# A change to a kernel

A Trainium2 kernel in Tile for eight cores. Each change is traced through the code before it is run; then its result is given, and at the end why.

## The inputs

From the reference program:

~~~python
kernel_name = 'mk_prb_d2_jaxref_r8_932597'
~~~

The reference program's inputs, by name, type and shape, before any split over the cores:

~~~text
L0_attn_x: bfloat16 [2, 1024, 512]
L0_attn_Wq: bfloat16 [512, 512]
L0_attn_bq: bfloat16 [512]
L0_attn_Wk: bfloat16 [512, 16]
L0_attn_bk: bfloat16 [16]
L0_attn_Wv: bfloat16 [512, 16]
L0_attn_bv: bfloat16 [16]
L0_attn_Wo: bfloat16 [512, 512]
L0_attn_bo: bfloat16 [512]
L0_ffn_w_gate_up: bfloat16 [2752, 512]
L0_ffn_w_down: bfloat16 [512, 1376]
L1_attn_Wq: bfloat16 [512, 512]
L1_attn_Wk: bfloat16 [512, 128]
L1_attn_Wv: bfloat16 [512, 128]
L1_attn_Wo: bfloat16 [512, 512]
L1_ffn_W_base: bfloat16 [512, 512]
L1_ffn_b_base: bfloat16 [512]
L1_ffn_W_router: bfloat16 [8, 512]
L1_ffn_lora_A: bfloat16 [8, 16, 512]
L1_ffn_lora_B: bfloat16 [8, 512, 16]
~~~

## The kernel

This version passes the check below. Parts that the changes do not touch are left out, as marked.

~~~python
import numpy as np
from concourse import bass, mybir
BF = mybir.dt.bfloat16
F32 = mybir.dt.float32
U32 = mybir.dt.uint32
ACT = mybir.ActivationFunctionType
OP = mybir.AluOpType
EPS = 1e-5
WGU = 4 * 344
WMI = 4 * 81
WDN = 12 * 64
WLB = 64
WTOT = WGU + WMI + WDN + WLB
OM = WGU
OD = WGU + WMI
OL = WGU + WMI + WDN
KV0 = 256 + 34
KV1 = 128 + 136
def input_shard_spec():
    s = ("core_a", "core_b", "hbm")
    return {
        "L0_ffn_w_gate_up": (s, None),
        "L0_ffn_w_down": (s, None),
        "L1_ffn_W_base": (s, None),
        "L1_ffn_W_router": (s, None),
        "L1_ffn_lora_A": (s, None, None),
        "L1_ffn_lora_B": (None, s, None),
    }
def _rope_tables():
    inv = 1.0 / 10000.0 ** (np.arange(0, 16, 2, dtype=np.float32) / np.float32(16))
    ang = np.arange(1024, dtype=np.float32)[:, None] * inv[None, :].astype(np.float32)
    cos, sin = np.cos(ang).astype(np.float32), np.sin(ang).astype(np.float32)
    r = np.arange(128)
    pair = (r % 16) // 2
    c = cos[:, pair].T
    s = sin[:, pair].T * np.where(r % 2 == 0, 1.0, -1.0)[:, None]
    both = np.stack([c, s]).astype(np.float32)
    return np.ascontiguousarray(both.reshape(2, 128, 8, 128).transpose(2, 1, 0, 3))
def _perm():
    p = np.zeros((128, 128), np.float32)
    r = np.arange(128)
    p[r, r ^ 1] = 1.0
    return p
def _fallback_tables():
    q = 128.0 * np.arange(8, dtype=np.float32)[:, None, None] + np.arange(128, dtype=np.float32)[None, :, None]
    rel = q - 128.0 * np.arange(8, dtype=np.float32)[None, None, :]
    return np.ascontiguousarray(rel), np.tile(np.arange(128, dtype=np.float32), (128, 1))
def _core_table():
    t = np.zeros((8, 128, 8), np.float32)
    r = np.arange(128)
    for pid in range(8):
        j = pid % 4
        for k in range(1, 4):
            t[pid, :, k - 1] = 1.0 if (j + k) % 4 > j else 0.0
            t[pid, :, k + 2] = 1.0 - t[pid, 0, k - 1]
        t[pid, :, 6] = (r // 16) % 2 == 0
        t[pid, :, 7] = (r // 16) % 2 == 1
    return t
def kernel(tc, ins, outs):
# ... lines 60 to 64 left out
    with ExitStack() as es:
# ... lines 66 to 71 left out
        psM = es.enter_context(tc.psum_pool(name="psM", bufs=2))
        def T(name, shape, dt=BF):
            return pool.tile(list(shape), dt, name=name)
# ... lines 75 to 95 left out
        def bcast(k, dst, src):
            cc.remote_dma_broadcast_einops(dst, src, remote_sem=sems[k], repeat="R p f -> S p R f")
            cc.wait_inc(sems[k], 16, acquire=[dst])
# ... lines 99 to 104 left out
        es.enter_context(tc.manual_schedule())
        inv = T("inv", [128, 256])
        nc.vector.memset(inv[:], 1.0 / 128.0)
        warm = T("warm", [128, 512])
        nc.vector.memset(warm[:], 0.5)
        wps = psS3.tile([128, 1536], F32, name="s3")
        for n in range(11):
            nc.tensor.matmul(wps[:, 512 * (n % 3) : 512 * (n % 3) + 512], lhsT=inv[:, 0:128], rhs=warm[:], start=True, stop=True)
        xs = [T("xB", [128, 512]), T("xA", [128, 512])]
        for c in range(2):
            nc.sync.dma_start(out=xs[c][:], in_=x[bass.ds(offs[c], 128), :])
        def ld(name, shape, src, eng=None, dt=BF):
            t = T(name, shape, dt)
            (eng or nc.sync).dma_start(out=t[:], in_=src)
            return t
        def row(name, src, n, eng=None):
            return ld(name, [128, n], src[:].unsqueeze(0).to_broadcast([128, n]), eng)
# ... lines 122 to 174 left out
        nc.gpsimd.affine_select(
            out=ident[:], in_=ident[:], pattern=[[-1, 128]], compare_op=OP.not_equal, fill=1.0, base=0, channel_multiplier=1
        )
        tri = T("tri", [128, 512])
        nc.gpsimd.memset(tri[:], 0.0)
        nc.gpsimd.affine_select(
            out=tri[:].rearrange("p (c n) -> p c n", n=128), in_=tri[:].rearrange("p (c n) -> p c n", n=128),
            pattern=[[0, 4], [1, 128]], compare_op=OP.is_ge, fill=-1.0e30, base=0, channel_multiplier=-1,
        )
        pv = nc.vector.partition_id()
# ... lines 185 to 202 left out
        def misc(shape, dt=F32):
            return psM.tile(shape, dt, name="misc")
        def ln_stats(src):
            st = work.tile([128, 6], F32, name="bnst")
            nc.vector.bn_stats(st[:], src)
            mv = work.tile([128, 2], F32, name="bnmv")
            nc.vector.bn_aggr(mv[:], st[:])
            ve = work.tile([128, 1], F32, name="bnve")
            nc.vector.tensor_scalar(out=ve[:], in0=mv[:, 1:2], scalar1=EPS, scalar2=None, op0=OP.add)
            rs = work.tile([128, 1], F32, name="bnrs")
            nc.gpsimd.tensor_tensor(out=rs[:], in0=ve[:], in1=mhalf[:], op=OP.pow)
            return mv, rs
        def ln_apply(src, mr):
            xn = work.tile([128, 512], BF, name="xn")
            nc.vector.tensor_scalar(
                out=xn[:], in0=src, scalar1=mr[0][:, 0:1], scalar2=mr[1][:, 0:1], op0=OP.subtract, op1=OP.mult
            )
            return xn
        def ln_T(xn, tp):
            for k in range(4):
                nc.tensor.transpose(tp[:, k, :], xn[:, 128 * k : 128 * k + 128], ident[:])
        xnT = T("xnT", [128, 4, 2, 128])
        Q0 = [T("Q0B", [128, 2, 4, 128]), T("Q0A", [128, 2, 4, 128])]
        kvp = psA.tile([128, 512], F32, name="acc")
        def k0():
            xa = [xnT[:, k].rearrange("p c n -> p (c n)") for k in range(4)]
            for k in range(4):
                nc.tensor.matmul(kvp[:, 0:256], lhsT=wkr[:, k], rhs=xa[k], start=(k == 0), stop=False)
            nc.tensor.matmul(kvp[:, 0:256], lhsT=bkr[:], rhs=inv[:], start=False, stop=True)
        def v0():
            for c in range(2):
                for k in range(4):
                    nc.tensor.matmul(
                        kvp[:, 256 + 16 * c : 272 + 16 * c], lhsT=xnT[:, k, c], rhs=wv[:, k], start=(k == 0), stop=False,
                        skip_group_check=True,
                    )
                nc.tensor.matmul(
                    kvp[:, 256 + 16 * c : 272 + 16 * c], lhsT=inv[:, 0:128], rhs=bv[:], start=False, stop=True, skip_group_check=True
                )
            nc.vector.tensor_copy(kvs0[:, 0:256], kvp[:, 0:256])
# ... lines 243 to 245 left out
        def q0_mm(c, qp, ct, o=0):
            for k in range(4):
                nc.tensor.matmul(qp[:, ct - o, :], lhsT=wq[:, k, 128 * ct : 128 * ct + 128], rhs=xnT[:, k, c], start=(k == 0), stop=False)
            nc.tensor.matmul(qp[:, ct - o, :], lhsT=bq[:, 128 * ct : 128 * ct + 128], rhs=inv[:, 0:128], start=False, stop=True)
        def q0_ev(c, qp):
            for a in range(2):
                nc.vector.tensor_scalar(
                    out=Q0[c][:, a], in0=qp[:], scalar1=ctab[:, 6 + a : 7 + a], scalar2=None, op0=OP.mult
                )
# ... lines 255 to 260 left out
        gps = [psS3.tile([128, 688], BF, name="s3"), psS2.tile([128, 688], BF, name="s2")]
        def wt_gu(kk):
            tp = gps[kk][:].rearrange("p (a b) -> p a b", a=2)
            for kl in range(2):
                k = 2 * kk + kl
                for t, sz in ((0, 128), (1, 128), (2, 88)):
                    nc.tensor.transpose(
                        tp[:, kl, 128 * t : 128 * t + sz], st_gu[0:sz, t, 128 * k : 128 * k + 128], ident[0:sz, 0:sz]
                    )
            nc.scalar.activation(wsend[:, 688 * kk : 688 * kk + 688], gps[kk][:], ACT.Copy)
        def wt_m():
            tp = misc([128, 4, 82], BF)
            for k in range(4):
                nc.tensor.transpose(tp[:, k, 0:81], st_m[:, 128 * k : 128 * k + 128], ident[0:81, 0:81])
            nc.vector.tensor_copy(wsendm[:, 0:WMI].rearrange("p (k c) -> p k c", k=4), tp[:, :, 0:81])
        def wt_dn():
            box = {}
            def part(h):
                if h == 0:
                    box["tp"] = misc([128, 4, 3, 64], BF)
                tp = box["tp"]
                for r in (2 * h, 2 * h + 1):
                    for t, sz in ((0, 128), (1, 128), (2, 88)):
                        i0 = 344 * r + 128 * t
                        nc.tensor.transpose(tp[0:sz, r, t, :], st_dn[:, i0 : i0 + sz], ident[0:64, 0:64])
                if h == 1:
                    dst = wsendd[:].rearrange("p (r t c) -> p r t c", r=4, t=3)
                    nc.vector.tensor_scalar(out=dst[:, :, 0:2, :], in0=tp[:, :, 0:2, :], scalar1=0.5, scalar2=None, op0=OP.mult)
                    nc.vector.tensor_scalar(out=dst[0:88, :, 2, :], in0=tp[0:88, :, 2, :], scalar1=0.5, scalar2=None, op0=OP.mult)
                    bcast(8, every_d[:], wsendd[:])
            return [lambda: part(0), lambda: part(1)]
        def wt_lb():
            tp = misc([128, 64], BF)
            nc.tensor.transpose(tp[:], st_lb[:].rearrange("p e r -> p (e r)"), ident[0:64, 0:64])
            nc.vector.tensor_copy(wsendm[:, WMI : WMI + WLB], tp[:])
            bcast(9, every_m[:], wsendm[:])
        mrB = ln_stats(xs[0][:])
        mrA = ln_stats(xs[1][:])
        xnB = ln_apply(xs[0][:], mrB)
        xnA = ln_apply(xs[1][:], mrA)
        wt_gu(0)
        bcast(1, every_g0[:], wsend[:, 0:344])
        tps = [misc([128, 4, 128], BF) for _ in range(2)]
        ln_T(xnB, tps[0])
        nc.vector.tensor_copy(xnT[:, :, 0, :], tps[0][:])
        ln_T(xnA, tps[1])
        nc.vector.tensor_copy(xnT[:, :, 1, :], tps[1][:])
        wt_gu(1)
        k0()
        v0()
        bcast(0, every_kv0[:], kvs0[:])
        qpB = [misc([128, 2, 128]) for _ in range(2)]
        for ct in range(4):
            q0_mm(0, qpB[ct // 2], ct, 2 * (ct // 2))
        nc.scalar.activation(Q0[0][:, 0, 0:2], qpB[0][:], ACT.Copy, scale=ctab[:, 6:7])
        nc.vector.tensor_scalar(out=Q0[0][:, 0, 2:4], in0=qpB[1][:], scalar1=ctab[:, 6:7], scalar2=None, op0=OP.mult)
        for h in range(2):
            nc.vector.tensor_scalar(
                out=Q0[0][:, 1, 2 * h : 2 * h + 2], in0=qpB[h][:], scalar1=ctab[:, 7:8], scalar2=None, op0=OP.mult
            )
        bcast(7, every_g1[:], wsend[:, 344:1376])
        def gu_w(R, t, sz, k):
            if k == 0:
                return every_g0[:, R, 128 * t : 128 * t + sz]
            return every_g1[:, R, 344 * (k - 1) + 128 * t : 344 * (k - 1) + 128 * t + sz]
        def mi_w(k, c0, c1):
            return every_m[:, :, 81 * k + c0 : 81 * k + c1]
        hT = T("hT", [128, 12, 2, 128])
        def ffn_tile(idx):
            R, t = idx // 3, idx % 3
            sz = 88 if t == 2 else 128
            box = {}
            def mm(u):
                fp = misc([128, 256])
                for k in range(4):
                    nc.tensor.matmul(
                        fp[0:sz], lhsT=gu_w(R + 4 * u, t, sz, k), rhs=xnT[:, k].rearrange("p c n -> p (c n)"),
                        start=(k == 0), stop=(k == 3),
                    )
                return fp
            def p0():
                g = mm(0)
                th = work.tile([128, 256], F32, name="th")
                nc.scalar.activation(th[0:sz], g[0:sz], ACT.Tanh, scale=0.5)
                box["g"], box["th"] = g, th
            def p1():
                g, th = box["g"], box["th"]
                t1 = work.tile([128, 256], F32, name="t1")
                nc.vector.scalar_tensor_tensor(out=t1[0:sz], in0=th[0:sz], scalar=1.0, in1=g[0:sz], op0=OP.add, op1=OP.mult)
                u = mm(1)
                nc.vector.tensor_tensor(out=hT[0:sz, idx].rearrange("p c n -> p (c n)"), in0=t1[0:sz], in1=u[0:sz], op=OP.mult)
            return [p0, p1]
        okt = T("okt", [128, 12, 16], F32)
        nc.gpsimd.memset(okt[:], 1.0)
        nphase = [0]
        class Stream:
            def __init__(self):
                self.q = []
                self.cols = 0
                self.slot = 0
                self.lag = []
                self.fill = []
                self.ncap = 0
                self.warm = {}
                self.pre = None
            def cap(self):
                return 1536 if self.ncap % 2 == 0 else 1024
            def tile(self):
                if self.pre is None:
                    if self.cap() == 1536:
                        self.pre = psS3.tile([128, 1536], F32, name="s3")
                    else:
                        self.pre = psS2.tile([128, 1024], F32, name="s2")
                return self.pre
            def prewarm(self, k):
                t = self.tile()
                for _ in range(k):
                    nc.tensor.matmul(t[:, 0:512], lhsT=inv[:, 0:128], rhs=warm[:], start=True, stop=True)
            def add(self, u):
                self.q.append(u)
                self.cols += u["cols"]
                if self.cols >= self.cap():
                    self.emit()
            def emit(self):
                if not self.q:
                    return
                us, n, cap = self.q, self.cols, self.cap()
                self.q, self.cols = [], 0
                s = self.tile()
                self.pre = None
                self.ncap += 1
                for _ in range(self.warm.get(self.slot, 0)):
                    nc.tensor.matmul(s[:, 0:512], lhsT=inv[:, 0:128], rhs=warm[:], start=True, stop=True)
                o = 0
                for u in us:
                    i = u["i"]
                    nc.tensor.matmul(
                        s[:, o : o + u["cols"]], lhsT=u["k"]()[32 * i : 32 * i + 32, :], rhs=u["q"]()[32 * i : 32 * i + 32],
                        start=(o % 512 == 0), stop=True, tile_position=(32 * i, 0), skip_group_check=True,
                    )
                    u["o"] = o
                    o += u["cols"]
                o = 0
                while o < len(us):
                    if us[o].get("mask"):
                        e = o
                        while e < len(us) and us[e].get("mask") and us[e]["o"] // 512 == us[o]["o"] // 512:
                            e += 1
                        a0, a1 = us[o]["o"], us[e - 1]["o"] + us[e - 1]["cols"]
                        nc.tensor.matmul(
                            s[:, a0:a1], lhsT=ident[:], rhs=tri[:, 0 : a1 - a0], start=False, stop=True, skip_group_check=True
                        )
                        o = e
                    else:
                        o += 1
                p = ppool.tile([128, 1536], BF, name="p")
                nc.scalar.activation(p[:, 0:n], s[:, 0:n], ACT.Exp, scale=0.25)
                self.lag.append((us, p))
                if len(self.lag) > 2:
                    self.flush()
                self.run_fill()
                self.slot += 1
            def later(self, k, f):
                self.fill.append((self.slot + k, f))
            def run_fill(self):
                self.fill.sort(key=lambda e: e[0])
                while self.fill and self.fill[0][0] <= self.slot:
                    self.fill.pop(0)[1]()
            def flush(self):
                us, p = self.lag.pop(0)
                for u in us:
                    for acc, dst, v in u["av"]:
                        t = acc.get()
                        acc["left"] -= 1
                        for n in range(u["cols"] // 128):
                            nc.tensor.matmul(
                                dst(t, u["h"] + n), lhsT=p[:, u["o"] + 128 * n : u["o"] + 128 * n + 128], rhs=v(u["i"], u["a"]),
                                start=(acc["first"] and n == 0), stop=(acc["left"] == 0 and n == u["cols"] // 128 - 1),
                                skip_group_check=True,
                            )
                        acc["first"] = False
                    for acc, dst, v in u["av"]:
                        for (lft, fn) in list(acc["ends"]):
                            if acc["left"] <= lft:
                                acc["ends"].remove((lft, fn))
                                fn(acc.get())
            def drain(self):
                self.emit()
                while self.lag:
                    self.flush()
                    self.slot += 1
                    self.run_fill()
                while self.fill:
                    self.fill.pop(0)[1]()
        class Acc(dict):
            def __init__(self, left):
                super().__init__(left=left, first=True, ends=[], t=None)
            def get(self):
                if self["t"] is None:
                    self["t"] = psA.tile([128, 16, 17], F32, name="acc")
                return self["t"]
        def dst_h(t, h):
            return t[:, h, :]
        def dst_a(t, h):
            return t[:, 2 * h + 1, :]
        def dst_2(t, h):
            return t[:].rearrange("p h d -> p (h d)")[:, 34 * h : 34 * h + 34]
        st = Stream()
        def normalize(acc, dst, ni, ncol):
            nh = ni * ncol
            r = work.tile([128, 16], F32, name="rden")
            nc.vector.reciprocal(r[:, 0:nh], acc[:, :, 16])
            nc.vector.tensor_tensor(
                out=dst, in0=acc[:, :, 0:16].rearrange("p (i c) d -> p i c d", c=ncol),
                in1=r[:, 0:nh].rearrange("p (i c) -> p i c", c=ncol).unsqueeze(3).to_broadcast([128, ni, ncol, 16]), op=OP.mult,
            )
            nc.vector.tensor_tensor(out=okt[:, nphase[0], 0:nh], in0=acc[:, :, 16], in1=r[:, 0:nh], op=OP.max)
            nphase[0] += 1
        def acc_out(t):
            u = work.tile([128, 16, 17], F32, name="accS")
            nc.vector.tensor_copy(u[:], t[:])
            return u
        kvl0 = T("kvl0", [128, 3, KV0])
        def recv_kv0(t):
            nc.vector.tensor_copy(kvl0[:, t - 1, :], every_kv0[:, bass.ds(partner[t], 1), :].rearrange("p o f -> p (o f)"))
        o0 = [T("o0B", [128, 512]), T("o0A", [128, 512])]
        def phase0(c, a, on_end):
            acc = Acc(32)
            def end(t):
                if (c, a) != (1, 1):
                    t = acc_out(t)
                normalize(t, o0[c][:, 256 * a : 256 * a + 256].rearrange("p (c i d) -> p i c d", c=4, i=4), 4, 4)
                on_end(c, a)
            acc["ends"].append((0, end))
            for t in range(4):
                src = kvs0[:] if t == 0 else kvl0[:, t - 1]
                for cc_ in range(2):
                    for i in range(4):
                        st.add({
                            "i": i, "a": a, "cols": 512, "h": 4 * i,
                            "k": lambda src=src, cc_=cc_: src[:, 128 * cc_ : 128 * cc_ + 128],
                            "q": lambda: Q0[c][:, a].rearrange("p c n -> p (c n)"),
                            "av": [(acc, dst_h, lambda i, a, src=src, cc_=cc_: src[:, 256 + 17 * cc_ : 273 + 17 * cc_])],
                        })
            st.emit()
        xn1T = T("xn1T", [128, 4, 2, 128])
        x1 = [T("x1B", [128, 512], F32), T("x1A", [128, 512], F32)]
        Q1 = T("Q1", [128, 2, 2, 4, 128])
        wq1 = T("wq1", [128, 4, 4, 128])
        perm = T("perm", [128, 128])
        zt = [None, None]
        def prep_w1():
            nc.gpsimd.tensor_tensor(out=x1[0][:], in0=xs[0][:], in1=bo[:], op=OP.add)
            nc.gpsimd.tensor_copy(perm[:], permf[:])
            vq = wq1r[:].rearrange("p k (g c d) -> p k c g d", g=8, c=4)
            for k in range(4):
                for ct in range(4):
                    nc.gpsimd.tensor_copy(wq1[:, k, ct].rearrange("p (g d) -> p g d", g=8), vq[:, k, ct])
        def z_begin(c):
            zt[c] = misc([128, 512])
            if c == 1:
                nc.tensor.matmul(zt[c][:], lhsT=ident[:], rhs=xs[c][:], start=True, stop=False)
                nc.tensor.matmul(zt[c][:], lhsT=inv[:, 0:128], rhs=bo[:], start=False, stop=False)
        def z_down(c, k0_, k1_):
            for k in range(k0_, k1_):
                sz = 88 if k % 3 == 2 else 128
                nc.tensor.matmul(
                    zt[c][:], lhsT=hT[0:sz, k, c], rhs=every_d[0:sz, :, 64 * k : 64 * k + 64],
                    start=(c == 0 and k == 0), stop=False,
                )
        oTs = {}
        def z_T(c, a):
            tp = misc([128, 2, 128], BF)
            for k in range(2):
                nc.tensor.transpose(tp[:, k, :], o0[c][:, 256 * a + 128 * k : 256 * a + 128 * k + 128], ident[:])
            if (c, a) not in oTs:
                oTs[c, a] = T(f"oT{c}{a}", [128, 2, 128])
            nc.vector.tensor_copy(oTs[c, a][:], tp[:])
        def z_wo(c, a):
            for k in range(2):
                nc.tensor.matmul(zt[c][:], lhsT=oTs[c, a][:, k], rhs=wo0[:, 2 * a + k], start=False, stop=(a == 1 and k == 1))
        xn1 = {}
        mrs = {}
        def post0_ln0(c):
            if c == 0:
                nc.vector.tensor_tensor(out=x1[c][:], in0=zt[c][:], in1=x1[c][:], op=OP.add)
            mrs[c] = ln_stats(x1[c][:] if c == 0 else zt[c][:])
            if c == 1:
                nc.scalar.activation(x1[c][:], zt[c][:], ACT.Copy)
        def post0_ln1(c):
            xn1[c] = ln_apply(x1[c][:], mrs[c])
        def post0_T(c):
            tp = misc([128, 4, 128], BF)
            ln_T(xn1[c], tp)
            nc.vector.tensor_copy(xn1T[:, :, c, :], tp[:])
        def rope_begin(pa, c, n, name):
            ab = []
            for t in range(2):
                u = work.tile([128, n, 128], BF, name=f"rp{t}{name}")
                nc.vector.tensor_tensor(out=u[:], in0=pa, in1=rope[c][:, t : t + 1, :].to_broadcast([128, n, 128]), op=OP.mult)
                ab.append(u)
            return ab
        def rope_end(ab, rt):
            nc.tensor.matmul(rt, lhsT=ident[:], rhs=ab[0][:], start=True, stop=False, skip_group_check=True)
            nc.tensor.matmul(rt, lhsT=perm[:], rhs=ab[1][:], start=False, stop=True, skip_group_check=True)
            return rt
        bx = {}
        def post0_k(c):
            kp = misc([128, 2, 128])
            for k in range(4):
                nc.tensor.matmul(kp[:, 0, :], lhsT=wk1[:, k], rhs=xn1T[:, k, c], start=(k == 0), stop=(k == 3))
            bx["k", c] = rope_begin(kp[:, 0:1, :], c, 1, "k"), kp[:, 0:1, :]
            bx["v", c] = kp
        def post0_v(c):
            kp = bx["v", c]
            for k in range(4):
                nc.tensor.matmul(kp[:, 1, :], lhsT=xn1T[:, k, c], rhs=wv1[:, k], start=(k == 0), stop=(k == 3), skip_group_check=True)
            nc.vector.tensor_copy(
                kv1s[c][:, 128:264].rearrange("p (g d) -> p g d", d=17)[:, :, 0:16], kp[:, 1].rearrange("p (g d) -> p g d", d=16)
            )
        def post0_kv0(c):
            post0_k(c)
            post0_v(c)
        def post0_kv1(c, send=True):
            rt = rope_end(*bx["k", c])
            if c == 1:
                nc.scalar.activation(kv1s[c][:, 0:128].unsqueeze(1), rt, ACT.Copy)
            else:
                nc.vector.tensor_copy(kv1s[c][:, 0:128].unsqueeze(1), rt)
            if send:
                bcast(2 + c, every_kv1[:, c], kv1s[c][:])
        def post0_q0(c, h):
            qp = misc([128, 2, 128])
            for cl in range(2):
                for k in range(4):
                    nc.tensor.matmul(qp[:, cl, :], lhsT=wq1[:, k, 2 * h + cl], rhs=xn1T[:, k, c], start=(k == 0), stop=(k == 3))
            bx["q", c, h] = rope_begin(qp[:], c, 2, f"q{h}"), qp[:]
        def post0_q1(c, h, act=False, aa=(0, 1)):
            rt = bx["q", c, h][1]
            if aa[0] == 0:
                rope_end(*bx["q", c, h])
            for a in aa:
                dst = Q1[:, c, a, 2 * h : 2 * h + 2]
                if act:
                    nc.scalar.activation(dst, rt, ACT.Copy, scale=ctab[:, 6 + a : 7 + a])
                else:
                    nc.vector.tensor_scalar(out=dst, in0=rt, scalar1=ctab[:, 6 + a : 7 + a], scalar2=None, op0=OP.mult)
        def post0_x1(c):
            nc.gpsimd.tensor_tensor(out=x1[c][:], in0=x1[c][:], in1=bb[:], op=OP.add)
        loraA = T("loraA", [128, 4, 8, 16])
        def prep_lora():
            for k in range(4):
                nc.gpsimd.tensor_copy(loraA[:, k], mi_w(k, 64, 80))
        def ffn1(c):
            bxf = {}
            def s0():
                lp = misc([128, 8])
                for k in range(4):
                    nc.tensor.matmul(lp[:], lhsT=xn1T[:, k, c], rhs=mi_w(k, 80, 81).rearrange("p r o -> p (r o)"), start=(k == 0), stop=(k == 3))
                lg = work.tile([128, 8], F32, name="lg")
                nc.vector.tensor_copy(lg[:], lp[:])
                m8 = work.tile([128, 8], F32, name="m8")
                i8 = work.tile([128, 8], U32, name="i8")
                nc.vector.max_with_indices(m8[:], i8[:], lg[:])
                fi = work.tile([128, 2], F32, name="fi")
                nc.vector.tensor_copy(fi[:], i8[:, 0:2])
                dl = work.tile([128, 1], F32, name="dl")
                nc.vector.tensor_tensor(out=dl[:], in0=m8[:, 1:2], in1=m8[:, 0:1], op=OP.subtract)
                ee = work.tile([128, 1], F32, name="ee")
                nc.scalar.activation(ee[:], dl[:], ACT.Exp)
                bxf["fi"], bxf["ee"] = fi, ee
            def s1():
                fi, ee = bxf["fi"], bxf["ee"]
                den = work.tile([128, 1], F32, name="den")
                nc.vector.tensor_scalar(out=den[:], in0=ee[:], scalar1=1.0, scalar2=0.5, op0=OP.add, op1=OP.mult)
                w0 = work.tile([128, 1], F32, name="w0")
                nc.vector.reciprocal(w0[:], den[:])
                w1 = work.tile([128, 1], F32, name="w1")
                nc.vector.tensor_tensor(out=w1[:], in0=w0[:], in1=ee[:], op=OP.mult)
                s0_ = work.tile([128, 8], F32, name="s0")
                nc.vector.tensor_scalar(out=s0_[:], in0=iota8[:], scalar1=fi[:, 0:1], scalar2=w0[:, 0:1], op0=OP.is_equal, op1=OP.mult)
                s1_ = work.tile([128, 8], F32, name="s1")
                nc.vector.tensor_scalar(out=s1_[:], in0=iota8[:], scalar1=fi[:, 1:2], scalar2=w1[:, 0:1], op0=OP.is_equal, op1=OP.mult)
                we = work.tile([128, 8], BF, name="we")
                nc.vector.tensor_tensor(out=we[:], in0=s0_[:], in1=s1_[:], op=OP.add)
                wr = work.tile([128, 8, 16], BF, name="wr")
                nc.vector.tensor_copy(wr[:], we[:].unsqueeze(2).to_broadcast([128, 8, 16]))
                bxf["wr"] = wr
            def s2():
                hp = misc([128, 2, 128])
                nc.tensor.matmul(hp[:, 0, :], lhsT=bxf["wr"][:].rearrange("p e r -> p (e r)"), rhs=ident[:], start=True, stop=True)
                for k in range(4):
                    nc.tensor.matmul(hp[:, 1, :], lhsT=loraA[:, k].rearrange("p e r -> p (e r)"), rhs=xn1T[:, k, c], start=(k == 0), stop=(k == 3))
                wT = work.tile([128, 128], F32, name="wT")
                nc.vector.tensor_copy(wT[:], hp[:, 0, :])
                hs = work.tile([128, 128], BF, name="hs")
                nc.vector.tensor_tensor(out=hs[:], in0=hp[:, 1, :], in1=wT[:], op=OP.mult)
                bxf["hs"] = hs
            def s3(k0_, k1_):
                if k0_ == 0:
                    bxf["z"] = misc([128, 512])
                z = bxf["z"]
                for k in range(k0_, k1_):
                    nc.tensor.matmul(z[:], lhsT=xn1T[:, k, c], rhs=mi_w(k, 0, 64), start=(k == 0), stop=False)
                if k1_ == 4:
                    nc.tensor.matmul(z[:], lhsT=bxf["hs"][:], rhs=every_m[:, :, WMI : WMI + WLB], start=False, stop=True)
                    nc.vector.tensor_tensor(out=x1[c][:], in0=z[:], in1=x1[c][:], op=OP.add)
            return [s0, s1, s2, lambda: s3(0, 2), lambda: s3(2, 4)]
        KVP = T("KVP", [128, 3, KV1])
        KS = T("KS", [128, 3, 128])
        VS = T("VS", [128, 3, 8, 2, 17])
        QS = T("QS", [128, 3, 2, 4, 128])
        ev1 = every_kv1[:].rearrange("p c r f -> p (c r) f")
        def recv_cross(t):
            src = every_kv1[:, 0][:, bass.ds(partner[t], 1), :].rearrange("p o f -> p (o f)")
            nc.vector.tensor_copy(KVP[:, t - 1], src)
        def recv_sel(t):
            src = ev1[:, bass.ds(isel[t], 1), :].rearrange("p o f -> p (o f)")
            nc.vector.tensor_copy(KS[:, t - 1], src[:, 0:128])
            for a in range(2):
                m = ctab[:, t - 1 : t] if a else ctab[:, t + 2 : t + 3]
                nc.vector.tensor_scalar(out=VS[:, t - 1, :, a], in0=src[:, 128:264].rearrange("p (g d) -> p g d", d=17), scalar1=m, scalar2=None, op0=OP.mult)
        def recv_q(t, a, h):
            nc.vector.tensor_copy(
                QS[:, t - 1, a, 2 * h : 2 * h + 2].rearrange("p c n -> p (c n)"),
                Q1[:, bass.ds(qsel[t], 1), a, 2 * h : 2 * h + 2].rearrange("p o c n -> p (o c n)"),
            )
        def vg(t):
            return lambda i, a: t[:, 17 * (2 * i + a) : 17 * (2 * i + a) + 17]
        O1 = T("O1", [128, 2, 4, 128])
        o1 = [O1[:, 0], O1[:, 1]]
        pB = T("pB", [128, 2, 16, 17], F32)
        dq = []
        def diagB(a):
            acc = Acc(4)
            acc["ends"].append((0, lambda t: nc.scalar.activation(pB[:, a], t[:], ACT.Copy)))
            for i in range(4):
                dq.append({
                    "i": i, "a": a, "cols": 512, "h": 4 * i, "mask": True,
                    "k": lambda: kv1s[0][:, 0:128], "q": lambda: Q1[:, 0, a].rearrange("p c n -> p (c n)"),
                    "av": [(acc, dst_h, vg(kv1s[0][:, 128:264]))],
                })
        def job(kind, t=0):
            if kind == "diagA":
                return kv1s[1][:, 0:128], Q1[:, 1], dst_a, vg(kv1s[1][:, 128:264]), True
            if kind == "own":
                return kv1s[0][:, 0:128], Q1[:, 1], dst_a, vg(kv1s[0][:, 128:264]), False
            if kind == "cross":
                return KVP[:, t - 1, 0:128], Q1[:, 1], dst_a, vg(KVP[:, t - 1, 128:264]), False
            return KS[:, t - 1], QS[:, t - 1], dst_2, lambda i, a: VS[:, t - 1, 2 * i + a].rearrange("p s d -> p (s d)"), False
        okf = T("okf", [128, 12, 16])
        ok9 = T("ok9", [128, 9], F32)
        okr = T("okr", [128, 1], F32)
        def flag_early():
            nc.vector.tensor_scalar(out=okf[:], in0=okt[:], scalar1=1.0e20, scalar2=None, op0=OP.is_le)
            nc.vector.tensor_reduce(out=ok9[:, 8:9], in_=okf[:], op=OP.min, axis=mybir.AxisListType.XY)
        def flip(ap, d):
            dims = [list(v) for v in ap.ap]
            off = ap.offset + dims[d][0] * (dims[d][1] - 1)
            dims[d][0] = -dims[d][0]
            return bass.AP(tensor=ap.tensor, offset=off, ap=dims)
        def flag_late(dst):
            nc.vector.tensor_scalar(out=ok9[:, 0:8], in0=okt[:, 11, 0:8], scalar1=1.0e20, scalar2=None, op0=OP.is_le)
            nc.vector.tensor_reduce(out=okr[:], in_=ok9[:], op=OP.min, axis=mybir.AxisListType.X)
            nc.vector.tensor_copy(dst, okr[:].to_broadcast([128, 2]))
        def phase1(ph, order, on_end):
            a, ch = ph // 2, ph % 2
            jobs = [job(*o) for o in order]
            total = 4 * len(jobs)
            acc = Acc(total)
            seq = [j[2] is dst_2 for pr in range(0, len(jobs), 2) for _ in range(4) for j in jobs[pr : pr + 2]]
            lastB = max(n for n, v in enumerate(seq) if v) + 1
            pBv = pB[:, a].rearrange("p (i c) d -> p i c d", c=4)[:, :, 2 * ch : 2 * ch + 2, :]
            def sec(t, s_):
                return t[:].rearrange("p (h s) d -> p h s d", s=2)[:, :, s_]
            def addB(out, t):
                nc.vector.tensor_tensor(
                    out=out.rearrange("p (i c) d -> p i c d", c=2), in0=sec(t, 0).rearrange("p (i c) d -> p i c d", c=2), in1=pBv, op=OP.add
                )
            def fin(t):
                t = acc_out(t)
                addB(sec(t, 0), t)
                r = work.tile([128, 16], F32, name="rden")
                nc.vector.reciprocal(r[:], t[:, :, 16])
                for s_ in range(2):
                    nc.vector.tensor_tensor(
                        out=O1[:, s_, ph].rearrange("p (h d) -> p h d", d=16), in0=sec(t, s_)[:, :, 0:16],
                        in1=r[:].rearrange("p (h s) -> p h s", s=2)[:, :, s_].unsqueeze(2).to_broadcast([128, 8, 16]), op=OP.mult,
                    )
                nc.vector.tensor_tensor(out=okt[:, nphase[0]], in0=t[:, :, 16], in1=r[:], op=OP.max)
                nphase[0] += 1
                on_end(2, ph)
            def finB(t):
                u = work.tile([128, 8, 17], F32, name="accB")
                addB(u[:], t)
                normalize(u[:], o1[0][:, ph].rearrange("p (i c d) -> p i c d", i=4, c=2), 4, 2)
                flag_early()
                on_end(0, ph)
            def finA(t):
                nphase[0] = 11
                normalize(sec(t, 1), o1[1][:, ph].rearrange("p (i c d) -> p i c d", i=4, c=2), 4, 2)
                on_end(1, ph)
            acc["ends"] += [(0, fin)] if ph < 3 else [(total - lastB, finB), (0, finA)]
            for pr in range(0, len(jobs), 2):
                for i in range(4):
                    for ks, q, dst, v, diag in jobs[pr : pr + 2]:
                        st.add({
                            "i": i, "a": a, "cols": 256, "h": 2 * i, "mask": diag,
                            "k": lambda ks=ks: ks, "q": lambda q=q: q[:, a, 2 * ch : 2 * ch + 2].rearrange("p c n -> p (c n)"),
                            "av": [(acc, dst, v)],
                        })
            st.emit()
# ... lines 773 to 775 left out
        def o1_T(c, ph):
            tp = misc([128, 128], BF)
            nc.tensor.transpose(tp[:], o1[c][:, ph], ident[:])
            nc.vector.tensor_copy(o1T[c][:, ph], tp[:])
        def o1_T2(ph):
            tp = misc([128, 2, 128], BF)
            for c in range(2):
                nc.tensor.transpose(tp[:, c], o1[c][:, ph], ident[:])
            nc.vector.tensor_copy(O1T[:, :, ph], tp[:])
        zl = [None, None]
        def z1_pre(c):
            zl[c] = misc([128, 512])
            for ph in range(3):
                nc.tensor.matmul(
                    zl[c][:], lhsT=o1T[c][:, ph], rhs=wo1[:, ph], start=(ph == 0), stop=False, skip_group_check=True,
                )
        def post1(c):
            z = zl[c]
            if c == 0:
                nc.tensor.matmul(z[:], lhsT=o1T[c][:, 3], rhs=wo1[:, 3], start=False, stop=True, skip_group_check=True)
                y = work.tile([128, 512], BF, name="yB")
                nc.vector.tensor_tensor(out=y[:], in0=z[:], in1=x1[c][:], op=OP.add)
# ... lines 798 to 801 left out
            for h in range(2):
                n0, n1 = 256 * h, 256 * h + 256
                nc.tensor.matmul(z[:, n0:n1], lhsT=o1T[c][:, 3], rhs=wo1[:, 3, n0:n1], start=False, stop=(h == 1), skip_group_check=True)
            ys = [work.tile([128, 258], BF, name="yA") for _ in range(2)]
            flag_late(ys[1][:, 256:258])
# ... lines 807 to 817 left out
        def any_bad():
            nc.vector.tensor_reduce(out=okr[:], in_=every_yA[1][:, :, 256], op=OP.min, axis=mybir.AxisListType.X)
            cnt = misc([1, 1])
            nc.tensor.matmul(cnt[:], lhsT=okr[:], rhs=mhalf[:], start=True, stop=True)
            nc.vector.tensor_scalar(out=badi[:], in0=cnt[:], scalar1=-63.75, scalar2=None, op0=OP.is_ge)
            return nc.values_load(badi[0:1, 0:1], min_val=0, max_val=1)
        def safe_head(i, q, kk, vv, mask, dst, first, last, flip):
            s = psS3.tile([128, 1536], F32, name="s3") if flip else psS2.tile([128, 1024], F32, name="s2")
            for h in range(2):
                sl = slice(512 * h, 512 * h + 512)
                nc.tensor.matmul(s[:, sl], lhsT=q[32 * i : 32 * i + 32], rhs=kk(h, i), start=True, stop=True, tile_position=(32 * i, 0))
                if mask is not None:
                    nc.tensor.matmul(s[:, sl], lhsT=ident[:], rhs=mask[:, sl], start=False, stop=True, skip_group_check=True)
            mx = work.tile([128, 1], F32, name="bnve")
            nc.vector.tensor_reduce(out=mx[:], in_=s[:, 0:1024], op=OP.max, axis=mybir.AxisListType.X)
            nm = work.tile([128, 1], F32, name="bnrs")
            nc.vector.tensor_scalar(out=nm[:], in0=mx[:], scalar1=-0.25, scalar2=None, op0=OP.mult)
            p = ppool.tile([128, 1536], BF, name="p")
            nc.scalar.activation(p[:, 0:1024], s[:, 0:1024], ACT.Exp, scale=0.25, bias=nm[:])
            tp = misc([128, 8, 128], BF)
            for m in range(8):
                nc.tensor.transpose(tp[:, m], p[:, 128 * m : 128 * m + 128], ident[:])
            pt = ppool.tile([128, 1536], BF, name="p")
            nc.vector.tensor_copy(pt[:, 0:1024].rearrange("p (m n) -> p m n", n=128), tp[:])
            for m in range(8):
                nc.tensor.matmul(
                    dst, lhsT=pt[:, 128 * m : 128 * m + 128], rhs=vv(m), start=(first and m == 0), stop=(last and m == 7),
                    skip_group_check=True,
                )
        def safe_norm(t, dst, c0, c1):
            v = t[:].rearrange("p (i c) d -> p i c d", c=4)[:, :, c0:c1]
            n = c1 - c0
            r = work.tile([128, 16], F32, name="rden")
            rv = r[:, 0 : 4 * n].rearrange("p (i c) -> p i c", c=n)
            nc.vector.reciprocal(rv, v[:, :, :, 16])
            nc.vector.tensor_tensor(
                out=dst, in0=v[:, :, :, 0:16], in1=rv.unsqueeze(3).to_broadcast([128, 4, n, 16]), op=OP.mult
            )
        def rerun():
            sx = nc.dram_tensor("safe_x1", (16, 128, 512), F32)
            sn = nc.dram_tensor("safe_xn", (16, 128, 512), BF)
            sq = nc.dram_tensor("safe_q", (16, 128, 1024), BF)
            sk = nc.dram_tensor("safe_kv", (16, 128, KV1), BF)
            def row2(ap):
                return ap.rearrange("o p f -> p (o f)")
# ... lines 863 to 865 left out
            def tiles_of(r):
                return [r + (r & 4), (r & 4) * 2 + 7 - (r & 3)]
            with tc.For_i(0, 8, 1) as r:
# ... lines 869 to 873 left out
                for c in range(2):
                    xn = ln_apply(xs[c][:], ln_stats(xs[c][:]))
                    tp = misc([128, 4, 128], BF)
                    ln_T(xn, tp)
                    nc.vector.tensor_copy(xnT[:, :, c, :], tp[:])
                nc.vector.tensor_copy(kb0, every_kv0[:, bass.ds(r & 4, 4), :])
                for c in range(2):
                    qp = misc([128, 4, 128])
                    for ct in range(4):
                        q0_mm(c, qp, ct)
                    q0_ev(c, qp)
                    for a in range(2):
                        t = psA.tile([128, 16, 17], F32, name="acc")
# ... lines 887 to 920 left out
            with tc.For_i(0, 8, 1) as r:
# ... lines 922 to 928 left out
                for c in range(2):
                    rel = work.tile([128, 8], F32, name="lg")
# ... lines 931 to 936 left out
                    for a in range(2):
                        t = psA.tile([128, 16, 17], F32, name="acc")
# ... lines 939 to 952 left out
                    z = zl[c]
                    nc.tensor.matmul(z[:], lhsT=o1T[c][:, 3], rhs=wo1[:, 3], start=False, stop=True, skip_group_check=True)
                    y = work.tile([128, 512], BF, name="yB")
                    nc.vector.tensor_tensor(out=y[:], in0=z[:], in1=x1[c][:], op=OP.add)
                    nc.sync.dma_start(out=ob[bass.ds(tl[c] * 128, 128), :], in_=y[:])
        def at(n, f):
            st.fill.append((n, f))
        def seq(n, fs, step=1):
            for m, f in enumerate(fs):
                at(n + m * step, f)
# ... lines 963 to 966 left out
        def q0A(h):
            if h == 0:
                qbox["q"] = misc([128, 4, 128])
            q0_mm(1, qbox["q"], 2 * h)
            q0_mm(1, qbox["q"], 2 * h + 1)
            if h == 1:
                q0_ev(1, qbox["q"])
        at(2, lambda: q0A(0))
        at(3, lambda: q0A(1))
        seq(4, wt_dn() + [wt_m, wt_lb])
        F0 = 7
        for idx in range(12):
            seq(F0 + 2 * idx, ffn_tile(idx))
        at(14, prep_w1)
        at(26, prep_lora)
        Z0 = F0 + 24
        at(Z0 - 2, lambda: z_T(0, 0))
        at(Z0 - 1, lambda: z_T(0, 1))
        at(Z0, lambda: z_begin(0))
        for r in range(6):
            at(Z0 + r, lambda r=r: z_down(0, 2 * r, 2 * r + 2))
        at(Z0 + 5, lambda: z_wo(0, 0))
        at(Z0 + 6, lambda: z_wo(0, 1))
        at(Z0 + 6, lambda: post0_ln0(0))
        at(Z0 + 7, lambda: post0_ln1(0))
        at(Z0 + 7, lambda: post0_x1(0))
        at(Z0 + 9, lambda: post0_T(0))
        at(Z0 + 11, lambda: post0_kv0(0))
        at(Z0 + 12, lambda: post0_q0(0, 0))
        at(Z0 + 13, lambda: post0_kv1(0))
        at(Z0 + 14, lambda: post0_q1(0, 0))
        at(Z0 + 14, lambda: post0_q0(0, 1))
        at(Z0 + 16, lambda: post0_q1(0, 1))
        at(Z0 + 15, lambda: z_begin(1))
        for r in range(6):
            at(Z0 + 15 + r, lambda r=r: z_down(1, 2 * r, 2 * r + 2))
        at(Z0 + 17, lambda: z_T(1, 0))
        at(Z0 + 19, lambda: z_wo(1, 0))
        for t in range(1, 4):
            at(Z0 + 16 + t, lambda t=t: recv_cross(t))
        def on_end0(c, a):
            pass
        for n in (0, 1, 4, 5, 6):
            st.warm[n] = 2 - n % 2
        for n in (Z0 + 7, Z0 + 8, Z0 + 9, Z0 + 10):
            st.warm[n] = 2 - n % 2
        st.warm[Z0 + 13] = 1
        for c in range(2):
            for a in range(2):
                phase0(c, a, on_end0)
        diagB(0)
        diagB(1)
        st.flush()
        st.flush()
        for u in dq[0:3]:
            st.add(u)
        z_T(1, 1)
        st.prewarm(2)
        z_wo(1, 1)
        post0_ln0(1)
        for u in dq[3:5]:
            st.add(u)
        for u in dq[5:8]:
            st.add(u)
        post0_ln1(1)
        post0_T(1)
        st.prewarm(2)
        post0_q0(1, 0)
        post0_k(1)
        us, p = st.lag.pop(0)
        st.lag = [(us[:1], p), (us[1:], p)] + st.lag
        post0_q1(1, 0, True, (0,))
        st.flush()
        post0_v(1)
        post0_kv1(1)
        post0_x1(1)
        def on_end1(c, ph):
            if ph < 3:
                st.later(2, lambda: o1_T2(ph))
                if ph == 2:
                    st.later(3, lambda: z1_pre(0))
            elif c == 0:
                st.later(1, lambda: o1_T(0, 3))
                st.later(1, lambda: z1_pre(1))
                st.later(2, lambda: post1(0))
            else:
                while st.fill:
                    st.fill.pop(0)[1]()
                o1_T(1, 3)
                post1(1)
        base = st.slot
        for t in range(1, 4):
            at(base + 1, lambda t=t: recv_q(t, 0, 0))
            at(base + 6, lambda t=t: recv_q(t, 0, 1))
            at(base + 8, lambda t=t: recv_q(t, 1, 0))
            at(base + 9, lambda t=t: recv_q(t, 1, 1))
        at(base, lambda: post0_q1(1, 0, False, (1,)))
        at(base + 1, lambda: post0_q0(1, 1))
        at(base + 3, lambda: post0_q1(1, 1))
        for t in range(1, 4):
            at(base + 2, lambda t=t: recv_sel(t))
        for n0, c in ((base + 4, 0), (base + 11, 1)):
            for dn, f in zip((0, 1, 3, 4, 5), ffn1(c)):
                at(n0 + dn, f)
        A1 = [("own",)] + [("cross", t) for t in (1, 2, 3)]
        V1 = [("var", t) for t in (1, 2, 3)]
        for n in range(base, base + 26):
            st.warm[n] = 1 + (n - base + st.ncap + 1) % 2
        for n in (base + 8, base + 9, base + 15, base + 16):
            st.warm[n] = 0
        st.warm[base + 1] -= 1
        for ph in range(3):
            phase1(ph, A1 + [("diagA",)] + V1, on_end1)
        phase1(3, V1 + A1 + [("diagA",)], on_end1)
        st.drain()
        with tc.If(any_bad() != 0):
            rerun()
~~~

## The check

Each version is built for the chip and then run in the instruction-level simulator with its race detector on. The run must end, and the outputs must be finite and agree with the reference within bounds. A version can fail by a data race, a semaphore race, a deadlock, NaN or inf, wrong values, a read of memory that it has not written, or a refusal by the build. The simulator fills memory that was never written with NaN and refuses most reads of bytes that still belong to an earlier tile. Tile gives a tile its slot at its first write; tiles of one tag take their slots in the order in which the code first writes them, while other ready work may be reordered; a deadlock over slots is found when the kernel is built.

## Change 1, to the kernel above

~~~diff
--- before.py
+++ after.py
@@ -362,6 +362,7 @@
                 self.fill = []
                 self.ncap = 0
                 self.warm = {}
+                self.warm2 = {}
                 self.pre = None
             def cap(self):
                 return 1536 if self.ncap % 2 == 0 else 1024
@@ -419,6 +420,9 @@
                 if len(self.lag) > 2:
                     self.flush()
                 self.run_fill()
+                for _ in range(self.warm2.get(self.slot, 0)):
+                    d = misc([128, 512])
+                    nc.tensor.matmul(d[:, 0:400], lhsT=inv[:, 0:128], rhs=warm[:, 0:400], start=True, stop=True)
                 self.slot += 1
             def later(self, k, f):
                 self.fill.append((self.slot + k, f))
@@ -626,11 +630,11 @@
                 nc.vector.tensor_copy(fi[:], i8[:, 0:2])
                 dl = work.tile([128, 1], F32, name="dl")
                 nc.vector.tensor_tensor(out=dl[:], in0=m8[:, 1:2], in1=m8[:, 0:1], op=OP.subtract)
+                bxf["fi"], bxf["dl"] = fi, dl
+            def s1():
+                fi = bxf["fi"]
                 ee = work.tile([128, 1], F32, name="ee")
-                nc.scalar.activation(ee[:], dl[:], ACT.Exp)
-                bxf["fi"], bxf["ee"] = fi, ee
-            def s1():
-                fi, ee = bxf["fi"], bxf["ee"]
+                nc.scalar.activation(ee[:], bxf["dl"][:], ACT.Exp)
                 den = work.tile([128, 1], F32, name="den")
                 nc.vector.tensor_scalar(out=den[:], in0=ee[:], scalar1=1.0, scalar2=0.5, op0=OP.add, op1=OP.mult)
                 w0 = work.tile([128, 1], F32, name="w0")
@@ -1070,11 +1074,12 @@
                 at(n0 + dn, f)
         A1 = [("own",)] + [("cross", t) for t in (1, 2, 3)]
         V1 = [("var", t) for t in (1, 2, 3)]
-        for n in range(base, base + 26):
-            st.warm[n] = 1 + (n - base + st.ncap + 1) % 2
+        for n in range(base, base + 25):
+            st.warm2[n] = 1 + (n - base + st.ncap + 1) % 2
         for n in (base + 8, base + 9, base + 15, base + 16):
-            st.warm[n] = 0
-        st.warm[base + 1] -= 1
+            st.warm2[n] = 0
+        st.warm2[base + 1] = 0
+        st.warm[base + 25] = st.warm[base + 26] = 1
         for ph in range(3):
             phase1(ph, A1 + [("diagA",)] + V1, on_end1)
         phase1(3, V1 + A1 + [("diagA",)], on_end1)
~~~

### Trace

1. The diff, in order.
 - `Stream.__init__`: adds the empty dict `self.warm2`.
 - `Stream.emit`: after `run_fill()` and before `self.slot += 1`, allocates `d = misc([128, 512])` (pool `psM`, tag "misc", `bufs=2`) `warm2[slot]` times and writes `d[:, 0:400]` by one matmul of `inv` and `warm`.
 - `ffn1`: the `ee` tile and its Exp move from `s0` to `s1`; `bxf` carries "dl" in place of "ee".
 - Tail: `st.warm` for base..base+25 becomes `st.warm2` for base..base+24, zero at +1, +8, +9, +15, +16; `st.warm` is 1 at base+25 and base+26; the line `st.warm[base + 1] -= 1` goes.

2. Names. `warm2` is read by `self.warm2.get(self.slot, 0)`, so slots without an entry give 0. `misc` is a local function of the kernel, defined before `Stream`, and a method can close over it. `st.warm2[base + 1] = 0` follows the range loop. No read of the old `st.warm[base + 1]` remains.

3. Legality of the dummy. `d` is F32 [128, 512], 2 KiB per partition, one bank; 400 columns fit in one matmul. `inv[:, 0:128]` and `warm[:, 0:400]` are bf16 SBUF tiles filled by `memset` at the start. K is 128 on both sides. Nothing reads `d`, so its unwritten columns 400 to 511 never appear in a value.

4. Slot numbers. `phase0` adds 32 units of 512 columns. With caps of 3 and 2 units, 12 emits take 30 units and a thirteenth takes 2. Four phases give 52 emits, slots 0 to 51, `ncap` 52. The `dq` units then go as 3 (cap 1536), 2 (cap 1024), 3 (cap 1536), slots 52, 53, 54. So base = 55 and `ncap` = 55 there. `1 + (n - base + 56) % 2` is 1 at even offsets and 2 at odd ones.

5. Each `phase1` has 8 jobs × 4 = 32 units of 256 columns; caps hold 6 and 4 units, so six emits take 30 and `st.emit()` takes the last 2, whichever parity is first. Seven emits a phase: ph 0 at base..+6, ph 1 at +7..+13, ph 2 at +14..+20, ph 3 at +21..+27. At base `lag` holds 2 entries: three after the split of the popped pair, less the explicit `st.flush()`. Hence emit n flushes emit n-2.

6. Does a dummy meet a "misc" tag with both slots held? First, how slots recycle: `zt[1]` is opened at Z0+15, `z_T(1, 0)` and `z_T(1, 1)` each take another misc tile, and `post0_ln0(1)` still reads `zt[1]` after that. With two strictly rotating slots the third tile would need the held one, and the program could not proceed; so a tile takes whichever slot is free. One held tile therefore leaves room for any number of dummies, each released by its own matmul.

7. Slot base: `q(1,0)` is held from `post0_q0(1, 0)`. The tile `kp` ended with `post0_v(1)` and `post0_kv1(1)`. `run_fill` at base runs `post0_q1(1, 0, False, (1,))`, the last reader of q(1,0), before the one dummy. No tile is held then.

8. Slots +1 to +3: `post0_q0(1, 1)` opens q(1,1) at +1, with no dummy there. At +2 only `recv_sel` runs; q(1,1) is held and 1 dummy uses the other slot. At +3 `post0_q1(1, 1)` finishes q(1,1), then 2 dummies run. One held tile at most.

9. Middle: +4 is `s0` (`lp`, read by one copy), +5 `s1` (no misc), +7 `s2` (`hp`, read by `wT` and `hs`), +8 `s3(0, 2)` opens z, +9 `s3(2, 4)` closes it. Dummies at +8 and +9 are zero. The second `ffn1` repeats this at +11, +12, +14, +15, +16, with +15 and +16 zero. Phase 0 ends when emit +6 is flushed at +8, so `o1_T2(0)` runs at +10; phase 1 ends at +15 and `o1_T2(1)` runs at +17. Both tiles are closed by their copy within the same fill.

10. The dangerous end: `zl[0]` and `zl[1]` are held together. Phase 2's last emit, +20, is flushed at +22, giving `o1_T2(2)` at +24 and `z1_pre(0)` at +25. In phase 3 the order is V1, own, cross, diagA; the var units are 1 to 8 and 9, 11, 13, 15, so `lastB` = 15. Phase 3 starts at `ncap` 76, caps 6, 4, 6, so unit 15 is in emit +23, flushed at +25. `finB` then schedules `o1_T(0, 3)` and `z1_pre(1)` for +26 and `post1(0)` for +27. Both slots are held from +26 to +27. Would a dummy land there? The last `warm2` key is base+24, so none does; at +24 no `zl` tile exists yet. The warmers at +25 and +26 write `s`, not misc. This question closes on `range(base, base + 25)`.

11. Can a dummy stall the PE in a cycle otherwise? A dummy waits for the last VectorE or ScalarE reader of an earlier misc tile. Every such reader stands before the dummy in the code, and depends only on work still earlier: `lp`'s copy on the four router matmuls, `hs` on `hp` and `wT`. No wait points forward.

12. PSUM state. The dummy's `start=True` clears the bits of its own bank and sets those of 400 columns; the Trainium skill's PSUM page says a `first_mm` clears bits in the whole 2 KiB bank it writes, only there. Could it hit a group still open? At +2, q(1,1) is the open tile and occupies another bank. Its successors in the bank (`lp`, `hp`, z, `z1_pre`) each begin with a `start=True` matmul, so stale bits do not add. Transposes overwrite.

13. Removal of the warmers from `s`. Does any unit rely on the warmer's bits? Units start with `start=(o % 512 == 0)`, so column 0 of each bank is a first matmul, and the 256-column second unit finds clear bits and overwrites. The `tri` matmul then adds to bits those units set. No dependence on the warmer.
 Row tiles: pairs of jobs share `i`, emits hold 6, 4 or 2 units, so each 512-column bank gets one row tile. That grouping is unchanged.

14. Warmers at +25 and +26: +25 has `ncap` 80 (the 1536 tile), +26 has 81 (the 1024 tile). Both write `s[:, 0:512]`, in bounds, before the units' `start=True`.

15. The `ee` move. `dl` is written by VectorE in `s0` at +4 and read in `s1` at +5, under the same key `bxf["dl"]` that `s0` stores. The next `dl` tile appears at +11, so one slot would already suffice. `ee` is written by ScalarE and read by `den` and `w1` in the same `s1`; no other reader of `bxf["ee"]` is printed. ScalarE's Exp stands after the `p` Exp of +5, which waits only on earlier matmuls, and `den` waits for it. Values are the same expression.

16. The left-out lines of `post1` use `zl[1]` and no dummy follows. Weighing: no value changes, no tile is read unwritten, and the riskiest access is the dummy's misc slot near `z1_pre`, closed by the last `warm2` key at base+24, ahead of the first hold at +25. The forecast is that this version passes.

Verdict before the run: it passes the check (chance of passing: 91 in 100).

### Result

The version passed the check.

## Why change 1 passed

A near version deadlocked:

~~~text
concourse.bass_interp.DeadlockException: Deadlock detected!
Tile misc_2435 (needed by I-2436, InstMatmult from kernel.py::425) is waiting for a slot of tag 'misc' (without tag= or offset=, a tile's tag is its name) of pool 'psM' (bufs=2); all of that tag's slots are held by misc_2403, misc_2431.
If the tiles on a line above must be live at the same time, raise bufs= for their tag or give some of them another tag.
Core 0, ins I-2438, InstMatmult from kernel.py::398 deadlocked waiting for instruction I-2436, InstMatmult from kernel.py::425 to start in instruction I-2438
[cut]
~~~

From that version to this one:

~~~diff
--- before.py
+++ after.py
@@ -1075,9 +1075,10 @@
         A1 = [("own",)] + [("cross", t) for t in (1, 2, 3)]
         V1 = [("var", t) for t in (1, 2, 3)]
-        for n in range(base, base + 28):
+        for n in range(base, base + 25):
             st.warm2[n] = 1 + (n - base + st.ncap + 1) % 2
         for n in (base + 8, base + 9, base + 15, base + 16):
             st.warm2[n] = 0
         st.warm2[base + 1] = 0
+        st.warm[base + 25] = st.warm[base + 26] = 1
         for ph in range(3):
             phase1(ph, A1 + [("diagA",)] + V1, on_end1)
~~~

The tightest place is the end of phase 3. `psM` has `bufs=2`, and `z1_pre(0)` at base+25 and `z1_pre(1)` at base+26 each take a "misc" tile. Tile `zl[0]` stays live until `post1(0)` at base+27, and `zl[1]` until `post1(1)`. From the fill of base+26 until `post1(0)`, both slots are taken.

In `emit` the dummies come after `run_fill()`. A dummy at base+26 would therefore wait for a slot that only a later TensorE matmul can lead to freeing.

The line that keeps this right is `for n in range(base, base + 25)`: the last dummy is at base+24, before either `zl` tile exists. The warmers at base+25 and base+26 go through `st.warm`, which writes the score tile `s`.

The near version had `range(base, base + 28)`, with one dummy at base+26. Its message says `misc_2435`, needed by matmul I-2436, finds all slots held by `misc_2403` and `misc_2431`; by the code these are `zl[0]` and `zl[1]`, the only "misc" tiles still live after that fill. Matmul I-2438 then waits for I-2436 to start.

The rule comes from the message: a tile waits while all slots of its tag are held. That each slot is held that long comes from the code. The two dummies at base+25 would still have had one free slot.

The trace in hindsight. Step 10 decided it: it placed `z1_pre(0)` at base+25 and `z1_pre(1)` at base+26, found both slots held until base+27, and closed on the last key, base+24. Recounted, with `lastB` = 15 in emit +23, flushed at +25, this stands, and the near version's message fits it. 

Step 6 inferred that a tile takes any free slot; the message's "all of that tag's slots are held" agrees. Step 16 touched left-out lines of `post1`, but the printed `z = zl[c]` carries the point. The pass settles the `ee` move and the dummies' PSUM bits for the simulator only; on the chip, not run.

To carry over. When filler work is given tiles of a shared two-slot tag, list for each slot number which tiles of that tag stay live past the fill, and check that no filler is issued while both are held by tiles freed only by later work.
